# A change to a kernel

A Trainium2 kernel in raw Bass. Each change is traced through the code before it is run; then its result is given, and at the end why.

## The inputs

From the reference program:

~~~python
kernel_name = 'mk_adaln_ffn_d4_seqx_r4_0d8495'
~~~

The reference program's inputs, by name, type and shape:

~~~text
x: float32 [2, 1024, 256]
cond_1024: float32 [2, 256]
mask_SxS_bk0: bool [1024, 1024]
L0_cond_weight: float32 [256, 256]
L0_ffn_gate_w: float32 [256, 32]
L0_ffn_shared_gate_w: float32 [256, 512]
L0_ffn_shared_up_w: float32 [256, 512]
L0_ffn_shared_down_w: float32 [512, 256]
L0_ffn_routed_gate_w: float32 [32, 256, 512]
L0_ffn_routed_up_w: float32 [32, 256, 512]
L0_ffn_routed_down_w: float32 [32, 512, 256]
L1_cond_Wq: float32 [256, 256]
L1_cond_Wk: float32 [256, 256]
L1_cond_Wv: float32 [256, 256]
L1_cond_Wt: float32 [256, 256]
L1_cond_Wo: float32 [256, 256]
L1_ffn_sim_matrix: float32 [256, 16]
L1_ffn_gates: float32 [16]
L1_ffn_q_proj: float32 [16, 256, 128]
L1_ffn_k_proj: float32 [16, 256, 128]
L1_ffn_v_proj: float32 [16, 256, 128]
L1_ffn_o_proj: float32 [16, 128, 256]
L2_cond_W_router: float32 [8, 512]
L2_cond_router_bias: float32 [8]
L2_cond_s_w1: float32 [2, 512, 256]
L2_cond_s_w3: float32 [2, 512, 256]
L2_cond_s_w2: float32 [2, 256, 512]
L2_cond_r_w1: float32 [8, 256, 256]
L2_cond_r_w2: float32 [8, 256, 256]
L2_ffn_gate_W: float32 [8, 256]
L2_ffn_w1_e: float32 [8, 256, 1024]
L2_ffn_w3_e: float32 [8, 256, 1024]
L2_ffn_w2_e: float32 [8, 1024, 256]
L2_ffn_w1_s: float32 [8, 256, 128]
L2_ffn_w3_s: float32 [8, 256, 128]
L2_ffn_w2_s: float32 [8, 128, 256]
L3_cond_router_W: float32 [512, 8]
L3_cond_router_bias: float32 [8]
L3_cond_w1: float32 [256, 512]
L3_cond_w3: float32 [256, 512]
L3_cond_w2: float32 [512, 256]
L3_cond_W1e: float32 [8, 256, 256]
L3_cond_W2e: float32 [8, 256, 256]
L3_ffn_Wg: float32 [256, 16]
L3_ffn_W1: float32 [16, 256, 512]
L3_ffn_b1: float32 [16, 512]
L3_ffn_W2: float32 [16, 512, 256]
L3_ffn_b2: float32 [16, 256]
~~~

## The kernel

This version passes the check below. Parts that the changes do not touch are left out, as marked.

~~~python
from contextlib import ExitStack
# ... lines 2 to 7 stand in the diff
ALU = mybir.AluOpType
ACT = mybir.ActivationFunctionType
AX_X = mybir.AxisListType.X
P = 128
B, S, D = 2, 1024, 256
T = B * S
NT = T // P
KD = D // P
CH = 512
NCH = T // CH
TPC = CH // P
TPB = S // P
FU = 512
UNIT = KD * FU * 2 + FU // P * D
# ... lines 22 to 30 left out
def build(nc, a, out):
    ctx = ExitStack()
    with ctx:
        def sb(name, shape, dt=F32, on=ctx):
            return on.enter_context(nc.sbuf_tensor("sb_" + name, shape, dt))
        def sem(name):
            return nc.alloc_semaphore(name=name)
# ... lines 38 to 40 left out
        rows2_in, rows2_out = scratch("rows2_in", SLOT_TILES2 * P), scratch("rows2_out", SLOT_TILES2 * P)
        rows3_in, rows3_out = scratch("rows3_in", E3 * CAP), scratch("rows3_out", E3 * CAP)
        xtok = sb("xtok", [P, NT, D])
        ctok = sb("ctok", [P, NT, D])
        acc = sb("acc", [P, NT, D])
        fx = sb("fx", [P, KD, T])
        fc = sb("fc", [P, KD, T])
        wbuf = sb("wbuf", [P, 2, 2 * UNIT])
        ident = sb("ident", [P, P])
        tri = sb("tri", [P, P])
        ones = sb("ones", [P, P])
        iota_e = sb("iota_e", [P, E0])
        condT = sb("condT", [P, KD, B])
        psum = ctx.enter_context(nc.psum_tensor("ps", [P, 8, 512], F32))
        def stage_load():
            loaded, cleared, made, zeroed = sem("ld_in"), sem("ld_cleared"), sem("ld_made"), sem("ld_zeroed")
# ... lines 57 to 85 left out
        def stage_to_features(tag, tok, feat):
            turned, used = sem(tag + "_turned"), sem(tag + "_used")
# ... lines 88 to 106 left out
        def stage_to_tokens(tag, feat, tok):
            turned = sem(tag + "_turned")
            with nc.Block() as block:
                @block.tensor
                def _(pe):
                    for b in range(8):
                        for q in range(2):
                            for k in range(KD):
                                t0 = (2 * b + q) * P
# ... lines 116 to 128 left out
        def stage_l0_cond():
            with ExitStack() as own:
                w = sb("l0c_w", [P, KD, D], on=own)
                w2 = sb("l0c_w2", [P, KD, D], on=own)
# ... lines 133 to 136 left out
                loaded, order, squares, norm, root, demod, folded, done = (
                    sem("l0c_" + n) for n in ("loaded", "order", "squares", "norm", "root", "demod", "folded", "done"))
                with nc.Block() as block:
# ... lines 140 to 143 left out
                    def _(dve):
# ... lines 145 to 148 left out
                        dve.tensor_tensor(w2[:], w[:], w[:], ALU.mult).then_inc(squares, 1)
# ... lines 150 to 159 left out
                        for n in range(8):
                            dve.wait_ge(done, n + 1)
                            b, c, o = n // 4, n // 2 % 2, n % 2
                            t0 = b * S + c * CH
                            dve.tensor_scalar(fc[:, o, t0:t0 + CH], psum[:, n, :], d[:, o, b:b + 1], None, ALU.mult)
# ... lines 165 to 169 left out
                    def _(pe):
                        pe.wait_ge(squares, 1)
                        for o in range(KD):
                            for k in range(KD):
                                last = pe.matmul(psum[:, 0, o * B:(o + 1) * B], w2[:, k, o * P:(o + 1) * P],
# ... lines 175 to 178 left out
                        for n in range(8):
                            b, c, o = n // 4, n // 2 % 2, n % 2
                            t0 = b * S + c * CH
                            for k in range(KD):
# ... lines 183 to 228 stand in the diff
                                    pe.wait_ge(added, 2 * (n - 1) + half + 1)
# ... lines 230 to 260 stand in the diff
                                to = acc[:, c * TPC + 2 * half:c * TPC + 2 * half + 2, :].rearrange("p i d -> p (i d)")
                                if u == 0:
                                    ins = dve.tensor_copy(to, psum[:, 4 + half, :])
# ... lines 264 to 277 stand in the diff
                        for r in range(2):
# ... lines 279 to 304 stand in the diff
                            for half in range(2):
                                if not first:
                                    pe.wait_ge(added, 16 * i + 2 * m + half - 1)
# ... lines 308 to 345 stand in the diff
                                    if not (first and m < NCH):
                                        dve.wait_ge(added, 16 * i + 2 * (m - NCH) + half + 1)
                                    for q in range(2):
                                        t = c * TPC + 2 * half + q
                                        ins = dve.scalar_tensor_tensor(
                                            out=acc[:, t, :], in0=psum[:, 4 + half, q * D:(q + 1) * D],
# ... lines 352 to 360 stand in the diff
            for i in range(NT):
                parts = [(feat[:, k, i * P:(i + 1) * P], wr[:, k, :]) for k in range(KD)]
                if extra is not None:
                    parts += [(extra[:, k, i // TPB, :], wr[:, KD + k, :]) for k in range(KD)]
                for n, (x, w) in enumerate(parts):
                    last = pe.matmul(psum[:, 0, i * E:(i + 1) * E], x, w, start=(n == 0), stop=(n == len(parts) - 1))
# ... lines 367 to 384 left out
        def stage_slots(tag, onehots, E, tiles, slots, tile_expert, last_tile):
            K = len(onehots)
            N = K * T
            with ExitStack() as own:
# ... lines 389 to 396 left out
                turned, copied, iotas, counted, started, ended, cols, order, experts = (
                    sem(f"{tag}_{n}") for n in ("turned", "copied", "iotas", "counted", "started", "ended", "cols",
                                                "order", "experts"))
                G = N // CH
                with nc.Block() as block:
# ... lines 402 to 427 left out
                    def _(act):
                        for g in range(G):
                            act.wait_ge(turned, g + 1)
                            act.copy(ohT[:, g * CH:(g + 1) * CH], psum[0:E, g % 4, :]).then_inc(copied, 1)
# ... lines 432 to 454 left out
        def stage_scatter(tag, rows, table, slots, K, bound=None):
            sent = sem(tag + "_sent")
# ... lines 457 to 465 left out
        def stage_gather(tag, table, slots, bufs, bound=None):
            got = sem(tag + "_got")
# ... lines 468 to 479 left out
        def stage_sorted_glu(tag, tiles, halves, weights, tile_expert, last_tile, rows_in, rows_out):
            NE = weights.shape[0]
            ring = 4 // halves
            F = halves * FU
            NF = F // P
            W = halves * UNIT
            with ExitStack() as own:
                r_in = sb(tag + "_rin", [P, 2, D], on=own)
                rT = sb(tag + "_rT", [P, 2, KD, P], on=own)
                sg = sb(tag + "_sg", [P, halves, FU], on=own)
                h = sb(tag + "_h", [P, halves, FU], on=own)
                hT = sb(tag + "_hT", [P, halves, FU], on=own)
                r_out = sb(tag + "_rout", [P, 2, D], on=own)
                w_in = [sem(f"{tag}_w_in{r}") for r in range(2)]
                x_in = [sem(f"{tag}_x_in{r}") for r in range(2)]
                stored = [sem(f"{tag}_stored{r}") for r in range(2)]
                wring = wbuf[:].rearrange("p r n -> p (r n)").rearrange("p (s n) -> p s n", s=ring)
                rows_t, rows_c, gate, silu, up, hidden, hid_t, hid_c, down, outc = (
                    sem(f"{tag}_{n}") for n in ("rows_t", "rows_c", "gate", "silu", "up", "hidden",
                                                "hid_t", "hid_c", "down", "outc"))
                src = rows_in.rearrange("(j p) d -> j p d", p=P)
                dst = rows_out.rearrange("(j p) d -> j p d", p=P)
                with nc.Block() as block:
                    @block.sync
                    def _(sp):
                        def load(e, r, place, first):
                            if not first:
                                sp.wait_ge(down, sp.value_load(last_tile[0:1, bass.ds(e - ring, 1)], min_val=1,
                                                               max_val=tiles + 1))
                            sp.dma_start(wring[:, place, :], weights[bass.ds(e, 1)].rearrange("e p n -> p (e n)")
                                         ).then_inc(w_in[r], 16)
                        for place in range(ring):
# ... lines 512 to 514 left out
                        with sp.Fori(1, NE // ring) as i:
                            for place in range(ring):
                                e = ring * i + place
# ... lines 518 to 533 left out
                    def wgate(place, k, v):
                        return wring[:, place, k * F + v * FU:k * F + (v + 1) * FU].rearrange("p s n -> p (s n)")
                    def wup(place, k, v):
                        return wring[:, place, (KD + k) * F + v * FU:(KD + k) * F + (v + 1) * FU].rearrange("p s n -> p (s n)")
                    def wdown(place, f):
                        return wring[:, place, 2 * KD * F + f * D:2 * KD * F + (f + 1) * D].rearrange("p s n -> p (s n)")
                    @block.tensor
                    def _(pe):
# ... lines 542 to 548 left out
                        def turn_hidden(j):
                            for v in range(halves):
                                pe.wait_ge(hidden, j * halves + v + 1)
# ... lines 552 to 556 left out
                        def down_product(j, first=False):
# ... lines 558 to 564 left out
                            last.then_inc(down, 1)
                        def tile(i, r, first=False, second=False, last_tile=False):
# ... lines 567 to 583 left out
                            for v in range(halves):
                                if not first:
                                    pe.wait_ge(hidden, (j - 1) * halves + v + 1)
# ... lines 587 to 648 left out
                    def _(dve):
                        def multiply(j, first):
                            for v in range(halves):
                                dve.wait_ge(up, j * halves + v + 1)
                                dve.wait_ge(silu, j * halves + v + 1)
                                if not first:
                                    dve.wait_ge(hid_t, (j - 1) * halves + v + 1)
                                dve.tensor_tensor(h[:, v, :], sg[:, v, :], psum[:, 2 + v, :], ALU.mult).then_inc(hidden, 1)
# ... lines 657 to 669 left out
        def stage_l0_route(own, rows):
            E = E0
            wr = sb("r0_w", [P, KD, E], on=own)
            L = sb("r0_L", [P, NT, E], on=own)
# ... lines 674 to 735 left out
        def stage_l1_project(w5, U, hm, differ):
            q = acc[:].rearrange("p i d -> p (i d)").rearrange("p (o t) -> p o t", o=KD)
            WQ, WK, WT = 0, 1, 3
            with ExitStack() as own:
# ... lines 740 to 745 left out
                part = sb("l1_part", [P, KD, B, 2], on=own)
# ... lines 747 to 846 left out
        def stage_l1_attend(U):
            with ExitStack() as own:
# ... lines 849 to 861 left out
                half = S // 2
# ... lines 863 to 978 left out
        def stage_l1_gating(rw, shared=None):
# ... lines 980 to 984 left out
            with ExitStack() as own:
# ... lines 986 to 991 left out
                L, tmp, oh1, oh2, gated = (sb(tag + "" + m, [P, n, E], on=own) for m in ("L", "tmp", "oh1", "oh2", "gated"))
                top, small = (sb(tag + "" + m, [P, n], on=own) for m in ("top", "small"))
                loaded, sq, done, order, roots, rooted, shifted, expd = (
                    sem(tag + m) for m in ("loaded", "sq", "done", "order", "roots", "rooted", "shifted", "expd"))
                with nc.Block() as block:
# ... lines 997 to 1028 left out
                    def _(dve):
# ... lines 1030 to 1047 left out
                        link(dve.tensor_tensor(L[:], L[:], gb[:].unsqueeze(1).to_broadcast([P, n, E]), ALU.subtract))
                        pick(dve, link, L[:], top[:], oh1[:], tmp[:], small[:], E, n)
                        link(dve.scalar_tensor_tensor(out=gated[:], in0=oh1[:], scalar=-1e30, in1=L[:],
                                                      op0=ALU.mult, op1=ALU.add))
                        pick(dve, link, gated[:], small[:], oh2[:], tmp[:], top[:], E, n)
                        link(dve.tensor_tensor(oh1[:], oh1[:], oh2[:], ALU.add))
                        link(dve.tensor_scalar(gated[:], L[:], 0.0, None, ALU.max))
                        link(dve.tensor_scalar(L[:], gated[:], 0.0, None, ALU.is_gt))
# ... lines 1056 to 1059 left out
                        link(dve.tensor_reduce(top[:], gated[:], AX_X, ALU.max))
                        dve.tensor_tensor(tmp[:], gated[:], over_e(top[:], E), ALU.subtract).then_inc(shifted, 1)
                        dve.wait_ge(expd, 1)
                        link(dve.tensor_tensor(tmp[:], tmp[:], L[:], ALU.mult))
                        link(dve.tensor_reduce(small[:], tmp[:], AX_X, ALU.add))
                        link(dve.reciprocal(small[:], small[:]))
                        dve.tensor_tensor(rw[:], tmp[:], over_e(small[:], E), ALU.mult)
        def stage_l1_qkv(rw, qkv):
            C3 = 3 * H1
            w = wbuf[:].rearrange("p r n -> p (r n)").rearrange("p (e k c) -> p e k c", e=E1, k=KD)
            loaded, cleared, done, added = (sem("q1_" + n) for n in ("loaded", "cleared", "done", "added"))
            with nc.Block() as block:
                @block.sync
                def _(sp):
                    sp.dma_start(w, a["l1_qkv"]).then_inc(loaded, 16)
                @block.tensor
                def _(pe):
                    def expert(e, first):
                        for i in range(NT):
                            if not (first and i < 4):
                                pe.wait_ge(added, NT * e + i - 3)
                            for k in range(KD):
                                last = pe.matmul(psum[:, i % 4, 0:C3], fc[:, k, i * P:(i + 1) * P],
                                                 w[:, bass.ds(e, 1), k, :].rearrange("p e c -> p (e c)"),
                                                 start=(k == 0), stop=(k == KD - 1))
                            last.then_inc(done, 1)
                    pe.wait_ge(loaded, 16)
                    expert(0, True)
                    with pe.Fori(1, E1) as e:
                        expert(e, False)
                @block.vector
                def _(dve):
                    dve.memset(qkv[:], 0.0).then_inc(cleared, 1)
                    dve.wait_ge(cleared, 1)
                    def expert(e, first):
                        for i in range(NT):
                            dve.wait_ge(done, NT * e + i + 1)
                            if not first:
                                dve.wait_ge(added, NT * (e - 1) + i + 1)
                            dve.scalar_tensor_tensor(out=qkv[:, i, :], in0=psum[:, i % 4, 0:C3],
                                                     scalar=rw[:, i, bass.ds(e, 1)], in1=qkv[:, i, :],
                                                     op0=ALU.mult, op1=ALU.add).then_inc(added, 1)
                    expert(0, True)
                    with dve.Fori(1, E1) as e:
                        expert(e, False)
        def stage_l1_causal(qkv, aoT, rinv):
            qk = acc[:].rearrange("p i d -> p (i d)").rearrange("p (o t) -> p o t", o=2)
            scale = float(H1) ** -0.5
            with ExitStack() as own:
# ... lines 1109 to 1114 left out
                cleared, cmd, td, tc, sd, scaled, sc2, maxd, negd, expd, ptd, ptc, pvd, pvc = (
                    sem("c1_" + n) for n in ("cleared", "cmd", "td", "tc", "sd", "scaled", "sc2", "maxd", "negd", "expd",
                                             "ptd", "ptc", "pvd", "pvc"))
                with nc.Block() as block:
# ... lines 1119 to 1164 left out
                    def _(act):
                        for n in range(8):
                            act.wait_ge(td, n + 1)
                            act.copy(qk[:, n // NCH, n % NCH * CH:(n % NCH + 1) * CH], psum[:, n % 2, :]).then_inc(tc, 1)
                        for n in range(NT):
# ... lines 1170 to 1174 left out
                            act.copy(aoT[:, n * P:(n + 1) * P], psum[:, 4 + n % 2, 0:P]).then_inc(pvc, 1)
                    @block.vector
                    def _(dve):
# ... lines 1178 to 1194 left out
                        for n in range(NT):
# ... lines 1196 to 1199 left out
                            if n >= 2:
                                dve.wait_ge(pvd, n - 1)
                            dve.tensor_copy(pT[:, n % 2, 0:w], psum[:, 2:4, :].rearrange("p c t -> p (c t)")[:, 0:w]
                                            ).then_inc(ptc, 1)
                        dve.wait_ge(expd, NT)
                        dve.reciprocal(rinv[:], sums[:])
        def stage_l1_out(rw, rinv, aoT):
            w = wbuf[:, 0, 0:E1 * D].rearrange("p (e c) -> p e c", c=D)
            loaded, ready, done, added = (sem("o1_" + n) for n in ("loaded", "ready", "done", "added"))
            with nc.Block() as block:
                @block.sync
                def _(sp):
                    sp.dma_start(w, a["l1_o"]).then_inc(loaded, 16)
                @block.tensor
                def _(pe):
                    def expert(e, first):
                        for i in range(NT):
                            if not (first and i < 4):
                                pe.wait_ge(added, NT * e + i - 3)
                            pe.matmul(psum[:, i % 4, 0:D], aoT[:, i * P:(i + 1) * P],
                                      w[:, bass.ds(e, 1), :].rearrange("p e c -> p (e c)"),
                                      start=True, stop=True).then_inc(done, 1)
                    pe.wait_ge(loaded, 16)
                    expert(0, True)
                    with pe.Fori(1, E1) as e:
                        expert(e, False)
                @block.vector
                def _(dve):
                    dve.tensor_tensor(rw[:], rw[:], over_e(rinv[:], E1), ALU.mult).then_inc(ready, 1)
                    dve.wait_ge(ready, 1)
                    def expert(e, first):
                        for i in range(NT):
                            dve.wait_ge(done, NT * e + i + 1)
                            if not first:
                                dve.wait_ge(added, NT * (e - 1) + i + 1)
                            dve.scalar_tensor_tensor(out=xtok[:, i, :], in0=psum[:, i % 4, 0:D],
                                                     scalar=rw[:, i, bass.ds(e, 1)], in1=xtok[:, i, :],
                                                     op0=ALU.mult, op1=ALU.add).then_inc(added, 1)
                    expert(0, True)
                    with dve.Fori(1, E1) as e:
                        expert(e, False)
        def stage_l1_same_rows(outer, w5, U, hm):
            WV, WO = 2, 4
            w = wbuf[:].rearrange("p r n -> p (r n)")
            wv = w[:, 0:E1 * KD * H1].rearrange("p (e k c) -> p e k c", e=E1, k=KD)
            wo = w[:, E1 * KD * H1:E1 * (KD * H1 + D)].rearrange("p (e c) -> p e c", c=D)
            cb = sb("f1_cb", [P, KD, B, P], on=outer)
            c = sb("f1_c", [P, KD, B], on=outer)
            rw = sb("f1_rw", [P, B, E1], on=outer)
            wloaded = sem("f1_wloaded")
            with ExitStack() as own:
# ... lines 1251 to 1261 left out
                loaded, lims, sd, maxd, expd, pd, pc, zd, zc, ztd, ztc, ohd, od, cd, order = (
                    sem("f1_" + n) for n in ("loaded", "lims", "sd", "maxd", "expd", "pd", "pc", "zd", "zc", "ztd", "ztc",
# ... lines 1264 to 1354 left out
            with ExitStack() as own:
# ... lines 1356 to 1360 left out
                vd, avd, outd, spread, turned, order = (
                    sem("f1_" + n) for n in ("vd", "avd", "outd", "spread", "turned", "order2"))
                with nc.Block() as block:
# ... lines 1364 to 1383 left out
                    def _(dve):
# ... lines 1385 to 1399 left out
                        for b in range(B):
                            dve.wait_ge(turned, b + 1)
                            half = xtok[:, b * TPB:(b + 1) * TPB, :]
                            dve.tensor_tensor(half, half, psum[:, 2 + b, 0:D].unsqueeze(1).to_broadcast([P, TPB, D]),
                                              ALU.add)
        def with_own_semaphores(part, *given):
# ... lines 1406 to 1410 left out
        def layer1():
            with ExitStack() as own:
# ... lines 1413 to 1419 left out
                def all_rows_masked_alike():
                    with ExitStack() as outer:
                        stage_l1_same_rows(outer, w5, U, hm)
                def any_mask():
                    stage_rows_times("v1", fx, w5[:, 2, :, :], ctok)
                    stage_l1_attend(U)
                    stage_to_features("o1", acc, fc)
                    stage_rows_times("w1", fc, w5[:, 4, :, :], ctok)
                    stage_to_features("b1", ctok, fc)
                    with ExitStack() as own2:
                        rw = sb("l1_rw", [P, NT, E1], on=own2)
                        rinv = sb("l1_rinv", [P, NT], on=own2)
                        qkv = sb("l1_qkv", [P, NT, 3 * H1], on=own2)
                        aoT = fx[:, 0, :]
                        stage_l1_gating(rw)
                        stage_l1_qkv(rw, qkv)
                        stage_l1_causal(qkv, aoT, rinv)
                        stage_l1_out(rw, rinv, aoT)
                    stage_to_features("a2", xtok, fx)
                with_own_semaphores(projections)
                count = nc.values_load(differ[0:1, 0:1], min_val=0, max_val=S * S)
                with nc.If(count == 0):
                    with_own_semaphores(all_rows_masked_alike)
                with nc.Else():
                    with_own_semaphores(any_mask)
                nc.end_all_ifs()
        def stage_sigmoid_top2(tag, router, bias, gates):
            E = E2
            with ExitStack() as own:
# ... lines 1449 to 1453 left out
                loaded, spread, done, sig, order = (sem(f"{tag}_{n}") for n in ("loaded", "spread", "done", "sig", "order"))
# ... lines 1455 to 1490 left out
        def stage_softmax_route(tag, own, E, router, picks):
# ... lines 1492 to 1496 left out
            loaded, done, shifted, expd, order = (sem(f"{tag}_{n}") for n in ("loaded", "done", "shifted", "expd", "order"))
            with nc.Block() as block:
# ... lines 1499 to 1510 left out
                def _(dve):
# ... lines 1512 to 1515 left out
                    dve.tensor_tensor(pr[:], tmp[:], over_e(small[:], E), ALU.subtract).then_inc(shifted, 1)
# ... lines 1517 to 1604 left out
        def stage_capacity_experts():
            NF = 4
            W = KD * FU + NF * D
            R2 = CAP - P
            with ExitStack() as own:
# ... lines 1610 to 1620 left out
                rows_t, rows_c, up, hidden, down, outc = (
# ... lines 1622 to 1821 left out
~~~

## The check

Each version is built for the chip and then run in the instruction-level simulator with its race detector on. The run must end, and the outputs must be finite and agree with the reference within bounds. A version can fail by a data race, a semaphore race, a deadlock, NaN or inf, wrong values, a read of memory that it has not written, or a refusal by the build. The simulator fills memory that was never written with NaN and refuses most reads of bytes that still belong to an earlier tile. The race detector takes semaphore waits and drains, with what follows from them, as order. Queue order serves between TensorE's matmuls and transposes, except in the row-tile case below; on another engine it does not order a compute instruction's write after an earlier compute instruction's read, whatever the distance. It also counts as data races, when nothing orders them, two engines on one PSUM bank and 32-partition quadrant, reads included; two matmuls from different row tiles of one tiling mode into one bank and quadrant; and two Pool instructions in which different Q7 cores both read or both write the same 16 partitions, the cores being counted from each operand's start partition. A wait on an engine's compute instruction covers its earlier compute instructions. Most reads of SBUF or PSUM bytes last written under another tensor's name are refused, padding included.

## Change 1, to the kernel above

~~~diff
--- before.py
+++ after.py
@@ -2,6 +2,7 @@
 import concourse.bass as bass
 from concourse import mybir
 F32 = mybir.dt.float32
+F32R = mybir.dt.float32r
 I32 = mybir.dt.int32
 U32 = mybir.dt.uint32
 U8 = mybir.dt.uint8
@@ -183,46 +184,57 @@
                                 last = pe.matmul(psum[:, n, :], wb[:, b, k, o * P:(o + 1) * P],
                                                  fx[:, k, t0:t0 + CH], start=(k == 0), stop=(k == KD - 1))
                             last.then_inc(done, 1)
+        def matmul_split(pe, to, w, x, start, stop):
+            pe.matmul(to, w[0], x[0], start=start, stop=False)
+            pe.matmul(to, w[0], x[1], start=False, stop=False)
+            return pe.matmul(to, w[1], x[0], start=False, stop=stop)
         def stage_glu(tag, feat, units):
             NU = units.shape[0]
             N = NU * NCH
             NF = FU // P
             with ExitStack() as own:
                 sg = sb(tag + "_sg", [P, 2, CH], on=own)
-                h = sb(tag + "_h", [P, 2, NF, CH], on=own)
+                product = sb(tag + "_product", [P, 2, CH], on=own)
+                ws = sb(tag + "_ws", [P, 2, UNIT], F32R, on=own)
+                fs = sb(tag + "_fs", [P, 2, 2, KD, CH], F32R, on=own)
+                hs = sb(tag + "_hs", [P, 2, NF, CH], F32R, on=own)
                 loaded = [sem(f"{tag}_w{u}") for u in range(NU)]
-                both, gated, hidden, down, added = (sem(f"{tag}_{n}") for n in ("both", "gated", "hidden", "down", "added"))
+                whigh, wsplit, fhigh, fsplit, both, gated, multiplied, high, hidden, down, added = (
+                    sem(f"{tag}_{n}") for n in ("whigh", "wsplit", "fhigh", "fsplit", "both", "gated", "multiplied",
+                                                "high", "hidden", "down", "added"))
                 with nc.Block() as block:
                     @block.sync
                     def _(sp):
                         for u in range(NU):
                             sp.dma_start(wbuf[:, u, 0:UNIT], units[u]).then_inc(loaded[u], 16)
-                    def wgate(u, k, f):
-                        return wbuf[:, u, k * FU + f * P:k * FU + (f + 1) * P]
-                    def wup(u, k, f):
-                        return wbuf[:, u, (KD + k) * FU + f * P:(KD + k) * FU + (f + 1) * P]
-                    def wdown(u, f):
-                        return wbuf[:, u, 2 * KD * FU + f * D:2 * KD * FU + (f + 1) * D]
+                    UP_END = 2 * KD * FU
+                    parts = [(0, UP_END), (UP_END, UNIT)]
+                    def wgate(k, f):
+                        return [ws[:, part, k * FU + f * P:k * FU + (f + 1) * P] for part in range(2)]
+                    def wup(k, f):
+                        return [ws[:, part, (KD + k) * FU + f * P:(KD + k) * FU + (f + 1) * P] for part in range(2)]
+                    def wdown(f):
+                        return [ws[:, part, UP_END + f * D:UP_END + (f + 1) * D] for part in range(2)]
                     @block.tensor
                     def _(pe):
                         def gate_up(n):
                             u, c = n // NCH, n % NCH
                             if c == 0:
-                                pe.wait_ge(loaded[u], 16)
+                                pe.wait_ge(wsplit, 2 * u + 1)
+                            pe.wait_ge(fsplit, n + 1)
                             for f in range(NF):
                                 m = n * NF + f
                                 if m >= 2:
-                                    pe.wait_ge(hidden, m - 1)
+                                    pe.wait_ge(multiplied, m - 1)
                                 for j, w in enumerate((wgate, wup)):
                                     for k in range(KD):
-                                        last = pe.matmul(psum[:, m % 2 * 2 + j, :], w(u, k, f),
-                                                         feat[:, k, c * CH:(c + 1) * CH],
-                                                         start=(k == 0), stop=(k == KD - 1))
+                                        last = matmul_split(pe, psum[:, m % 2 * 2 + j, :], w(k, f),
+                                                            [fs[:, n % 2, part, k, :] for part in range(2)],
+                                                            k == 0, k == KD - 1)
                                 last.then_inc(both, 1)
-                        gate_up(0)
-                        for n in range(N):
-                            if n + 1 < N:
-                                gate_up(n + 1)
+                        def down_all(n):
+                            if n % NCH == 0:
+                                pe.wait_ge(wsplit, 2 * (n // NCH) + 2)
                             pe.wait_ge(hidden, NF * (n + 1))
                             for half in range(2):
                                 if n >= 1:
@@ -230,31 +242,75 @@
                                 for q in range(2):
                                     for f in range(NF):
                                         t0 = (2 * half + q) * P
-                                        last = pe.matmul(psum[:, 4 + half, q * D:(q + 1) * D],
-                                                         h[:, n % 2, f, t0:t0 + P], wdown(n // NCH, f),
-                                                         start=(f == 0), stop=(f == NF - 1))
+                                        last = matmul_split(pe, psum[:, 4 + half, q * D:(q + 1) * D],
+                                                            [hs[:, part, f, t0:t0 + P] for part in range(2)],
+                                                            wdown(f), f == 0, f == NF - 1)
                                 last.then_inc(down, 1)
+                        gate_up(0)
+                        for n in range(N):
+                            if n + 1 < N and (n + 1) % NCH:
+                                gate_up(n + 1)
+                            down_all(n)
+                            if n + 1 < N and (n + 1) % NCH == 0:
+                                gate_up(n + 1)
                     @block.scalar
                     def _(act):
+                        def weights_high(u):
+                            act.wait_ge(loaded[u], 16)
+                            if u:
+                                act.wait_ge(down, 2 * NCH * u)
+                            for lo, hi in parts:
+                                act.copy(ws[:, 0, lo:hi], wbuf[:, u, lo:hi]).then_inc(whigh, 1)
+                        def features_high(n):
+                            if n >= 2:
+                                act.wait_ge(both, NF * (n - 1))
+                            c = n % NCH
+                            act.copy(fs[:, n % 2, 0, :, :], feat[:, :, c * CH:(c + 1) * CH]).then_inc(fhigh, 1)
+                        def hidden_high(m):
+                            n, f = m // NF, m % NF
+                            if n and f == 0:
+                                act.wait_ge(down, 2 * n)
+                            act.wait_ge(multiplied, m + 1)
+                            act.copy(hs[:, 0, f, :], product[:, m % 2, :]).then_inc(high, 1)
+                        features_high(0)
+                        weights_high(0)
                         for m in range(N * NF):
+                            n, f = m // NF, m % NF
+                            if f == 0 and n and n % NCH == 0:
+                                hidden_high(m - 1)
+                                weights_high(n // NCH)
+                            if f == 0 and n + 1 < N:
+                                features_high(n + 1)
                             act.wait_ge(both, m + 1)
                             if m >= 2:
-                                act.wait_ge(hidden, m - 1)
+                                act.wait_ge(multiplied, m - 1)
                             act.activation(sg[:, m % 2, :], psum[:, m % 2 * 2, :], ACT.Silu).then_inc(gated, 1)
+                            if m and not (f == 0 and n % NCH == 0):
+                                hidden_high(m - 1)
+                        hidden_high(N * NF - 1)
                     @block.vector
                     def _(dve):
-                        def multiply(n):
-                            if n >= 2:
-                                dve.wait_ge(down, 2 * (n - 1))
-                            for f in range(NF):
-                                m = n * NF + f
-                                dve.wait_ge(gated, m + 1)
-                                dve.tensor_tensor(h[:, n % 2, f, :], sg[:, m % 2, :], psum[:, m % 2 * 2 + 1, :],
-                                                  ALU.mult).then_inc(hidden, 1)
-                        multiply(0)
-                        for n in range(N):
-                            if n + 1 < N:
-                                multiply(n + 1)
+                        def weights_low(u):
+                            for q, (lo, hi) in enumerate(parts):
+                                dve.wait_ge(whigh, 2 * u + q + 1)
+                                dve.tensor_tensor(ws[:, 1, lo:hi], wbuf[:, u, lo:hi], ws[:, 0, lo:hi],
+                                                  ALU.subtract).then_inc(wsplit, 1)
+                        def features_low(n):
+                            dve.wait_ge(fhigh, n + 1)
+                            c = n % NCH
+                            dve.tensor_tensor(fs[:, n % 2, 1, :, :], feat[:, :, c * CH:(c + 1) * CH],
+                                              fs[:, n % 2, 0, :, :], ALU.subtract).then_inc(fsplit, 1)
+                        def multiply(m):
+                            dve.wait_ge(gated, m + 1)
+                            if m >= 2:
+                                dve.wait_ge(hidden, m - 1)
+                            dve.tensor_tensor(product[:, m % 2, :], sg[:, m % 2, :], psum[:, m % 2 * 2 + 1, :],
+                                              ALU.mult).then_inc(multiplied, 1)
+                        def hidden_low(m):
+                            dve.wait_ge(high, m + 1)
+                            dve.tensor_tensor(hs[:, 1, m % NF, :], product[:, m % 2, :], hs[:, 0, m % NF, :],
+                                              ALU.subtract).then_inc(hidden, 1)
+                        def add(n):
                             u, c = n // NCH, n % NCH
                             for half in range(2):
                                 dve.wait_ge(down, 2 * n + half + 1)
@@ -264,14 +320,37 @@
                                 else:
                                     ins = dve.tensor_tensor(to, psum[:, 4 + half, :], to, ALU.add)
                                 ins.then_inc(added, 1)
+                        features_low(0)
+                        weights_low(0)
+                        for m in range(N * NF):
+                            n, f = m // NF, m % NF
+                            new_unit = f == 0 and n and n % NCH == 0
+                            if new_unit:
+                                hidden_low(m - 1)
+                                add(n - 1)
+                                weights_low(n // NCH)
+                            if f == 0 and n + 1 < N:
+                                features_low(n + 1)
+                            multiply(m)
+                            if m and not new_unit:
+                                hidden_low(m - 1)
+                            if f == 0 and n and n % NCH:
+                                add(n - 1)
+                        hidden_low(N * NF - 1)
+                        add(N - 1)
         def stage_gelu_experts(tag, feat, experts, gates, scale_before, scale_after):
             NF = 2
             W = KD * NF * P + NF * D
             NE = experts.shape[0]
             with ExitStack() as own:
                 h = sb(tag + "_h", [P, 2, NF, CH], on=own)
+                hs = sb(tag + "_hs", [P, 2, 2, NF, CH], F32R, on=own)
+                fs = sb(tag + "_fs", [P, 2, KD, T], F32R, on=own)
+                ws = sb(tag + "_ws", [P, 2, 2, W], F32R, on=own)
                 loaded = [sem(f"{tag}_w{r}") for r in range(2)]
-                up, hidden, down, added, scaled = (sem(f"{tag}_{n}") for n in ("up", "hidden", "down", "added", "scaled"))
+                whigh, wsplit, fhigh, fsplit, up, raw, high, hidden, down, added, scaled = (
+                    sem(f"{tag}_{n}") for n in ("whigh", "wsplit", "fhigh", "fsplit", "up", "raw", "high", "hidden",
+                                                "down", "added", "scaled"))
                 with nc.Block() as block:
                     @block.sync
                     def _(sp):
@@ -279,26 +358,35 @@
                             sp.dma_start(wbuf[:, r, 0:W], experts[r]).then_inc(loaded[r], 16)
                         with sp.Fori(1, NE // 2) as i:
                             for r in range(2):
-                                sp.wait_ge(down, 8 * (2 * i + r - 1))
+                                sp.wait_ge(wsplit, 2 * i + r - 1)
                                 sp.dma_start(wbuf[:, r, 0:W], experts[bass.ds(2 * i + r, 1)].rearrange("e p n -> p (e n)")
                                              ).then_inc(loaded[r], 16)
                     def w1(r, k, f):
-                        return wbuf[:, r, k * NF * P + f * P:k * NF * P + (f + 1) * P]
+                        return [ws[:, r, part, k * NF * P + f * P:k * NF * P + (f + 1) * P] for part in range(2)]
                     def w2(r, f):
-                        return wbuf[:, r, KD * NF * P + f * D:KD * NF * P + (f + 1) * D]
+                        return [ws[:, r, part, KD * NF * P + f * D:KD * NF * P + (f + 1) * D] for part in range(2)]
+                    def pairs(pair, engine):
+                        pair(0, True, False)
+                        with engine.Fori(1, NE // 2 - 1) as i:
+                            pair(i, False, False)
+                        pair(NE // 2 - 1, False, True)
+                    def expert_to_split(m, last):
+                        return {1: (1, 1), 5: None if last else (2, 0)}.get(m)
                     @block.tensor
                     def _(pe):
                         def up_part(i, m, first):
                             r, c = m // NCH, m % NCH
                             if c == 0:
-                                pe.wait_ge(loaded[r], 16 * (i + 1))
+                                pe.wait_ge(wsplit, 2 * i + r + 1)
+                            if first and r == 0:
+                                pe.wait_ge(fsplit, c + 1)
                             for f in range(NF):
-                                if not first:
-                                    pe.wait_ge(hidden, 16 * i + 2 * m + f - 3)
+                                if not (first and m < 2):
+                                    pe.wait_ge(raw, 16 * i + 2 * m + f - 3)
                                 for k in range(KD):
-                                    last = pe.matmul(psum[:, (2 * m + f) % 4, :], w1(r, k, f),
-                                                     feat[:, k, c * CH:(c + 1) * CH],
-                                                     start=(k == 0), stop=(k == KD - 1))
+                                    last = matmul_split(pe, psum[:, (2 * m + f) % 4, :], w1(r, k, f),
+                                                        [fs[:, part, k, c * CH:(c + 1) * CH] for part in range(2)],
+                                                        k == 0, k == KD - 1)
                                 last.then_inc(up, 1)
                         def down_part(i, m, first):
                             pe.wait_ge(hidden, 16 * i + 2 * m + 2)
@@ -308,38 +396,65 @@
                                 for q in range(2):
                                     for f in range(NF):
                                         t0 = (2 * half + q) * P
-                                        last = pe.matmul(psum[:, 4 + half, q * D:(q + 1) * D],
-                                                         h[:, m % 2, f, t0:t0 + P], w2(m // NCH, f),
-                                                         start=(f == 0), stop=(f == NF - 1))
+                                        last = matmul_split(pe, psum[:, 4 + half, q * D:(q + 1) * D],
+                                                            [hs[:, m % 2, part, f, t0:t0 + P] for part in range(2)],
+                                                            w2(m // NCH, f), f == 0, f == NF - 1)
                                 last.then_inc(down, 1)
-                        def pair(i, first):
+                        def pair(i, first, last):
                             up_part(i, 0, first)
                             for m in range(2 * NCH):
                                 if m + 1 < 2 * NCH:
-                                    up_part(i, m + 1, first and m + 1 < 2)
+                                    up_part(i, m + 1, first)
                                 down_part(i, m, first and m == 0)
-                        pair(0, True)
-                        with pe.Fori(1, NE // 2) as i:
-                            pair(i, False)
+                        pairs(pair, pe)
                     @block.scalar
                     def _(act):
-                        def pair(i, first):
+                        def weights_high(i, e, r):
+                            act.wait_ge(loaded[r], 16 * (i + e // 2 + 1))
+                            act.copy(ws[:, r, 0, :], wbuf[:, r, 0:W]).then_inc(whigh, 1)
+                        def pair(i, first, last):
                             for m in range(2 * NCH):
+                                split = expert_to_split(m, last)
+                                if split:
+                                    if not (first and m == 1):
+                                        act.wait_ge(down, 16 * i + 2 * m - 2)
+                                    weights_high(i, *split)
                                 for f in range(NF):
                                     act.wait_ge(up, 16 * i + 2 * m + f + 1)
                                     if not (first and m < 2):
+                                        act.wait_ge(hidden, 16 * i + 2 * m + f - 3)
+                                    act.activation(h[:, m % 2, f, :], psum[:, (2 * m + f) % 4, :],
+                                                   ACT.Gelu).then_inc(raw, 1)
+                                    if not (first and m < 2):
                                         act.wait_ge(down, 16 * i + 2 * m - 2)
-                                    act.activation(h[:, m % 2, f, :], psum[:, (2 * m + f) % 4, :],
-                                                   ACT.Gelu).then_inc(hidden, 1)
-                        pair(0, True)
-                        with act.Fori(1, NE // 2) as i:
-                            pair(i, False)
+                                    act.wait_ge(raw, 16 * i + 2 * m + f + 1)
+                                    act.copy(hs[:, m % 2, 0, f, :], h[:, m % 2, f, :]).then_inc(high, 1)
+                        weights_high(0, 0, 0)
+                        for c in range(NCH):
+                            act.copy(fs[:, 0, :, c * CH:(c + 1) * CH], feat[:, :, c * CH:(c + 1) * CH]).then_inc(fhigh, 1)
+                        pairs(pair, act)
                     @block.vector
                     def _(dve):
+                        def weights_low(i, e, r):
+                            dve.wait_ge(whigh, 2 * i + e + 1)
+                            dve.tensor_tensor(ws[:, r, 1, :], wbuf[:, r, 0:W], ws[:, r, 0, :],
+                                              ALU.subtract).then_inc(wsplit, 1)
+                        weights_low(0, 0, 0)
+                        for c in range(NCH):
+                            dve.wait_ge(fhigh, c + 1)
+                            dve.tensor_tensor(fs[:, 1, :, c * CH:(c + 1) * CH], feat[:, :, c * CH:(c + 1) * CH],
+                                              fs[:, 0, :, c * CH:(c + 1) * CH], ALU.subtract).then_inc(fsplit, 1)
                         dve.tensor_scalar(acc[:], acc[:], scale_before, None, ALU.mult).then_inc(scaled, 1)
                         dve.wait_ge(scaled, 1)
-                        def pair(i, first):
+                        def pair(i, first, last):
                             for m in range(2 * NCH):
+                                split = expert_to_split(m, last)
+                                if split:
+                                    weights_low(i, *split)
+                                for f in range(NF):
+                                    dve.wait_ge(high, 16 * i + 2 * m + f + 1)
+                                    dve.tensor_tensor(hs[:, m % 2, 1, f, :], h[:, m % 2, f, :], hs[:, m % 2, 0, f, :],
+                                                      ALU.subtract).then_inc(hidden, 1)
                                 r, c = m // NCH, m % NCH
                                 for half in range(2):
                                     dve.wait_ge(down, 16 * i + 2 * m + half + 1)
@@ -352,9 +467,7 @@
                                             scalar=gates[:, t, bass.ds(2 * i + r, 1)], in1=acc[:, t, :],
                                             op0=ALU.mult, op1=ALU.add)
                                     ins.then_inc(added, 1)
-                        pair(0, True)
-                        with dve.Fori(1, NE // 2) as i:
-                            pair(i, False)
+                        pairs(pair, dve)
                         dve.wait_ge(added, 8 * NE)
                         dve.tensor_scalar(ctok[:], acc[:], scale_after, None, ALU.mult)
         def logits_on_pe(pe, feat, wr, E, extra=None):
~~~

### Trace

1. The hunks in order.
 - Header: adds the dtype name `F32R`.
 - `matmul_split`: three matmuls into one output. Only the first carries `start`, only the last carries `stop`.
 - `stage_glu` buffers: `h` goes. `product`, `ws`, `fs`, `hs` come in, with semaphores `whigh, wsplit, fhigh, fsplit, multiplied, high`.
 - `stage_glu` PE: waits on `wsplit`, `fsplit` and `multiplied`; banks 0-3 for gate/up, 4-5 for down; the order of `gate_up` and `down_all` is set in a loop.
 - `stage_glu` act: high parts of weights, features and hidden, plus Silu.
 - `stage_glu` dve: low parts, `multiply(m)`, and `add(n)` placed in a loop over m.
 - `stage_gelu_experts`: buffers `hs, fs, ws`; semaphores `raw, high, whigh, wsplit, fhigh, fsplit`; `sp` now waits on `wsplit`; `pairs` peels the first and last pair.

2. Space. Persistent tensors per partition: `xtok, ctok, acc, fx, fc` are 5 x 16384 = 81920 bytes. `wbuf` is 4 x 3072 x 4 = 49152, since UNIT = 2048 + 1024. `ident, tri, ones` add 1536 and `condT` adds 16. That gives 132624 plus the small `iota_e`.
 - The glu stage adds `sg` 4096, `product` 4096, `ws` 24576, `fs` 16384 and `hs` 16384 = 65536, for 198160.
 - The gelu stage has W = 1024: `h` 8192, `hs` 16384, `fs` 32768, `ws` 16384 = 73728, for 206352.
 - The Trainium skill's SBUF page gives about 208 KiB usable. About 6,500 bytes remain for `gates` (64 bytes per expert) and `iota_e`. The printed figures fit. What callers hold besides these is left out.

3. Operands. Do the `F32R` tensors have legal writers? They are written by `act.copy` and `tensor_tensor` in SBUF, with 4-byte elements, before the PE reads them. Both matmul operands are `F32R`, and outputs are 512 or 256 fp32 columns, so at most one bank. No printed line makes them illegal.

4. Accumulation. In `down_all`, q = 0 and q = 1 share bank 4 + half at columns 0:256 and 256:512. The q = 1 `start` clears the bits of the whole bank, but the q = 0 sum is already complete and its data stay. `start=(f == 0)` reaches only the first of the three products. This closes.

5. Glu start, NF = 4, NCH = 4.
 - act: `features_high(0)` gives fhigh 1; `weights_high(0)` gives whigh 1, 2.
 - dve: fsplit 1, then wsplit 1, 2.
 - PE `gate_up(0)`: `wait_ge(wsplit, 1)` and `wait_ge(fsplit, 1)` pass. m = 0 fills banks 0, 1 (both 1) and m = 1 fills banks 2, 3 (both 2).
 - m = 2 waits `multiplied` >= 1, m = 3 waits >= 2.

6. Are `product` and `sg` slots reused safely? dve m = 2 waits `hidden` >= 1, and `hidden_low(0)` had waited `high` >= 1, so both readers of slot 0 are finished. act m = 2 waits `multiplied` >= 1 before writing `sg` slot 0. `hidden_low(0)` reads what `multiply(0)` wrote; act's `high` 1 followed `multiplied` 1, which orders the read. This closes.

7. First trips on each engine up to m = 3.
 - act m = 0: `features_high(1)` (fhigh 2), Silu, gated 1. m = 1: gated 2, `hidden_high(0)`. m = 2: gated 3, `hidden_high(1)`. m = 3: gated 4, `hidden_high(2)`.
 - dve m = 0: `features_low(1)` (fsplit 2), multiplied 1. m = 1: multiplied 2, hidden 1. m = 2: multiplied 3, hidden 2. m = 3: multiplied 4, hidden 3.
 - PE finishes `gate_up(0)` at both 4.

8. The PE order next. In the loop at n = 0, `(n + 1) % NCH` is 1, so `gate_up(1)` comes before `down_all(0)`. Inside `gate_up(1)`, m = 4, 5, 6, 7 wait `multiplied` >= 3, 4, 5, 6 through `pe.wait_ge(multiplied, m - 1)`. No increment of `down` precedes the end of `gate_up(1)`.

9. act m = 4: `features_high(2)` waits both >= 4 and gives fhigh 3. Silu(4) gives gated 5. `hidden_high(3)` waits multiplied 4 and gives high 4. act m = 5: both 6 arrives, since PE m = 5 needs only multiplied 4; it then waits multiplied >= 4 and Silu(5) gives gated 6. `hidden_high(4)` then waits `down` >= 2. That stops act, but gated 6 is already out, so dve could still run `multiply(5)`.

10. dve m = 4: n = 1, f = 0. `features_low(2)` passes at fhigh 3. `multiply(4)` waits gated 5 and hidden 3, and gives multiplied 5. `hidden_low(3)` gives hidden 4. Then `if f == 0 and n and n % NCH: add(n - 1)` holds with n % 4 = 1, so `add(0)` runs. Its first line is `dve.wait_ge(down, 2 * n + half + 1)`, which is down >= 1.

11. Does `down` reach 1? Only `down_all(0)` raises it to 1, and the PE reaches that after m = 7 of `gate_up(1)`. PE m = 6 passes at multiplied 5. PE m = 7 waits multiplied >= 6. The sixth increment belongs to `multiply(5)`, which stands after `add(0)` in the dve stream. dve waits for the PE and the PE waits for dve. The old dve code called `multiply(n + 1)` whole, four products, before waiting on `down` for chunk n; the new loop does only the first of the four.

12. Could another increment break the cycle? `multiplied` is incremented only in `multiply`, and `down` only in `down_all`. At the stop: multiplied 5, down 0, both 7, gated 6, hidden 4, high 4. act waits down >= 2 in `hidden_high(4)`. Nothing further can move. Timing plays no part, since each wait depends on fixed program order. N is at least NCH = 4 for any NU >= 1, so n = 1 always exists.

13. Gelu stage, briefly. With i = 0, PE does `up_part(0)` and `up_part(1)`, then `down_part(0)`. m = 1, f = 0 waits nothing, because the guard exempts `first and m < 2`; m = 2 waits raw >= 1 and 2. dve at m waits `high`, gives `hidden`, then waits `down`. At m = 0, dve needs down 1, and PE `up_part(1)` needs no dve work except fsplit 2, so it passes. At m = 1, PE `up_part(2)` waits raw 1, 2, which act supplied. No similar cycle shows there. The `sp` wait at i = 1, r = 0 is wsplit >= 1, after the low part of expert 0 was taken, which frees `wbuf` slot 0.

14. Weighing. Space and operand legality show no refusal. The slot accesses in the first glu trips are ordered. The cycle between `add(0)` on dve and m = 7 of `gate_up(1)` on the PE is certain on every schedule, and it falls in the second chunk of `stage_glu`. The forecast is a hang.

Verdict before the run: it deadlocks (chance of passing: 3 in 100).

### Result

The version deadlocked.

~~~text
DeadlockException: Deadlock detected!
simulate(): machine quiescent with 31 timeline(s) still parked — deadlock:
  core 0 I-1036: parked on SemWait { wait: SyncWait { sync_type: semaphore, id: 136, ant_name: Some("g0_down"), wait_mode: sem_ge_imm, wait_value: Some(2), wait_reg: None }, receive_overhead_ns: 4 }
  core 0 I-1128: parked on SemWait { wait: SyncWait { sync_type: semaphore, id: 136, ant_name: Some("g0_down"), wait_mode: sem_ge_imm, wait_value: Some(1), wait_reg: None }, receive_overhead_ns: 7 }
  core 0 I-1213: parked on SemWait { wait: SyncWait { sync_type: semaphore, id: 97, ant_name: Some("barrier_Pool_Activation_PE_DVE_SP_release"), wait_mode: sem_ge_imm, wait_value: Some(1), wait_reg: None }, receive_overhead_ns: 0 }
  core 0 I-1215: parked on SemWait { wait: SyncWait { sync_type: semaphore, id: 96, ant_name: Some("barrier_Pool_Activation_PE_DVE_SP_gather"), wait_mode: sem_ge_imm, wait_value: Some(4), wait_reg: None }, receive_overhead_ns: 8 }
  core 0 I-681: parked on SemWait { wait: SyncWait { sync_type: semaphore, id: 133, ant_name: Some("g0_multiplied"), wait_mode: sem_ge_imm, wait_value: Some(6), wait_reg: None }, receive_overhead_ns: 29 }
[cut]
~~~

## Trying a fix

Steps 10 and 11 found it: `g0_down` wanted at 1 is `add(0)` on the Vector engine, `g0_multiplied` at 6 is TensorE's m = 7, and `g0_down` at 2 is `hidden_high(4)`. The repair must issue `multiply(5)` before `add(0)`; placing `add` at `f == 1` does.

~~~diff
--- before.py
+++ after.py
@@ -335,5 +335,5 @@
                             if m and not new_unit:
                                 hidden_low(m - 1)
-                            if f == 0 and n and n % NCH:
+                            if f == 1 and n % NCH:
                                 add(n - 1)
                         hidden_low(N * NF - 1)
~~~

`gate_up(n)` needs `multiplied` at most 4n + 2, now supplied by `multiply(4n + 1)` before `add(n - 1)`. That product needs only `gated` 4n + 2 and `hidden` 4n, both out before the `down` waits. Counts stay as they were, and `down_all(n)` still finds its `added`. At a unit change `add(n - 1)` keeps its place. The remaining risk is a race or a numeric fault hidden behind the hang, perhaps in the gelu stage, whose printed waits close. Chance of passing: 83 in 100.

The patched version passed the check.

The run confirms that moving `add` to `f == 1` clears the hang and that the gelu stage holds in the simulator; the patched version was not run on a chip. The patch cures the fault and keeps the split products; it only moves `add(n - 1)` one step of m later in the vector order. "The repair must issue" is too strong: by the code, `down_all(0)` between m = 5 and m = 7 on the PE would also break the cycle (not run).

## Why change 1 failed

The deciding rule comes from the code: each engine's waits stand in program order, and here those of two engines form a cycle, so no schedule avoids it. The kernel before the change called `multiply(n + 1)` whole before it waited on `down` for chunk n. A chip would hang too; the Trainium skill's "Debugging Trainium Hangs" names unsatisfiable semaphore waits as a cause.

The trace in hindsight. The forecast was right. Step 11 decided it, on steps 8 to 10, which hold. Steps 2 and 3 found no refusal in the printed lines, with what callers hold left out; the simulator ran this version, so the build did not refuse it. Step 13 covered only the first gelu trips. The stop came in `g0`, so the failing run says nothing about the gelu stage; the patched version passed the whole check, and no second fault showed.

To carry over. When a software-pipelined loop is recut from whole chunks to single steps, place each engine's wait for the previous chunk's result after all the increments that the producing engine needs before it starts that result, or let the producing engine start that result before it waits for the later increments. Run the first overlapped chunk by hand on every engine.
